# A change to a kernel

A Trainium2 kernel in raw Bass. Each change is traced through the code before it is run; then its result is given, and at the end why.

## The inputs

From the reference program:

~~~python
kernel_name = 'mk_recurrent_d2_jaxref_r8_1112e0'
~~~

The reference program's inputs, by name, type and shape:

~~~text
L0_attn_x: float32 [16, 256, 128]
L0_attn_W_qkv: float32 [384, 128]
L0_attn_W_out: float32 [128, 128]
L0_attn_b_out: float32 [128]
L0_ffn_gate_w: float32 [128, 8]
L0_ffn_w1: float32 [8, 128, 64]
L0_ffn_b1: float32 [8, 64]
L0_ffn_w2: float32 [8, 64, 128]
L0_ffn_b2: float32 [8, 128]
L1_attn_theta_K: float32 [128, 128]
L1_attn_theta_V: float32 [128, 128]
L1_attn_theta_Q: float32 [128, 128]
L1_attn_W0: float32 [128, 128]
L1_attn_b0: float32 [128]
L1_ffn_Wg: float32 [128, 8]
L1_ffn_W1: float32 [8, 128, 512]
L1_ffn_b1: float32 [8, 512]
L1_ffn_W2: float32 [8, 512, 128]
L1_ffn_b2: float32 [8, 128]
~~~

## The kernel

This version passes the check below. Parts that the changes do not touch are left out, as marked.

~~~python
from contextlib import ExitStack
import concourse.bass as bass
from concourse import mybir
F32 = mybir.dt.float32
BF16 = mybir.dt.bfloat16
I32 = mybir.dt.int32
U32 = mybir.dt.uint32
ALU = mybir.AluOpType
ACT = mybir.ActivationFunctionType
AX = mybir.AxisListType
P = 128
LN_EPS = 1e-5
# ... lines 13 to 26 left out
HALVES = 2
UNIT = HALVES * P
RING = 4
ROW = P + 2
COL_ID, COL_W = P, P + 1
CHOICES = 2
def two_block_kernel(nc, x, W_qkv, W_out, b_out, gate_w, w1_0, b1_0, w2_0, b2_0,
                     theta_K, theta_V, theta_Q, W0, b0, Wg, W1, b1, W2, b2, out):
    seqs, seq_len, D = x.shape
    E = gate_w.shape[1]
    HID0 = E * w1_0.shape[2]
    F = W1.shape[2]
    assert D == P and seq_len == 2 * P
    n_tiles = seqs * seq_len // P
    groups = n_tiles // TILES
    J0 = HID0 // P
# ... lines 43 to 56 stand in the diff
            return ctx.enter_context(nc.sbuf_tensor(name, shape, dt))
        def bank(name):
            return ctx.enter_context(nc.psum_tensor(name, [P, 512], F32))
        def sem(name):
            return ctx.enter_context(nc.semaphore(name))
        x_all = sb("x_all", [P, n_tiles, D])
        w1_all = sb("w1_all", [P, E, F])
        w2_all = sb("w2_all", [P, HT, D])
# ... lines 65 to 69 left out
        nat = sb("nat", [P, 8, P])
# ... lines 71 to 74 left out
        b2_all = sb("b2_all", [P, E, D])
# ... lines 76 to 85 left out
        b1T = sb("b1T", [P, HT + J0])
# ... lines 87 to 94 left out
        expert_of = sb("expert_of", [E, J0, P], BF16)
        before = sb("before", [P, P], BF16)
# ... lines 97 to 103 stand in the diff
        v4 = [sb(f"v4{b}", [P, TILES]) for b in range(2)]
        seed = [sb(f"seed{b}", [P, TILES], I32) for b in range(2)]
# ... lines 106 to 134 left out
        slot = [sb(f"slot_{i}", [P, CHOICES, TILES], U32) for i in range(2)]
        filled = sb("filled", [P, E])
        send = [[sb(f"send{i}_{c}", [P, TILES, ROW]) for c in range(CHOICES)] for i in range(2)]
        cnt_f = sb("cnt_f", [1, E])
# ... lines 139 to 145 stand in the diff
        nT = [sb(f"nT_{i}", [P, TILES, P]) for i in range(2)]
        qkT = [sb(f"qkT_{i}", [P, TILES, P]) for i in range(2)]
# ... lines 148 to 154 left out
        s1 = sb("s1", [P, n_tiles, D])
        ring = sb("ring", [P, RING, HALVES, ROW])
# ... lines 157 to 165 stand in the diff
        res_c = [w1_all[:, :, :].rearrange("p e (a d) -> p (e a) d", d=D), w2_all[:, :, :]]
        psA = [bank(f"psA{i}") for i in range(2)]
# ... lines 168 to 176 stand in the diff
        w_small = sem("w_small")
        w_l0 = sem("w_l0")
        w_l1 = sem("w_l1")
        consts = sem("consts")
        pool_order = sem("pool_order")
        prep_ps = sem("prep_ps")
        prep_sb = sem("prep_sb")
        prep_dve = sem("prep_dve")
        count_order = sem("count_order")
# ... lines 186 to 203 stand in the diff
            "kT_ps", "kT_ready", "qT_ps", "qT_ready", "n_ps", "n_ready", "qk_ps", "qk_ready",
            "cross_ps", "cross_ready", "res_ps", "res_ready",
            "qk_raw", "cross_raw", "res_raw", "s1_raw",
# ... lines 207 to 212 left out
            "u1_ps", "u1_ready", "res2_ps", "res2_ready", "u2_ps", "u2_ready", "o_ps",
            "s1_ready",
# ... lines 215 to 230 stand in the diff
        assert J0 == 4 and JOINS_C == 3 and LEVELS == 7
        PERIOD = (
            "C kT", "C landed", "C qT", "D half4", "A ln0", "B hid0 0", "C gram_q", "D join4",
            "A xt0", "C sel1", "C resid", "B hid0 1", "D half5", "C gram_n", "A lg0", "D join5",
            "B hid0 2", "A k", "C gram_x", "A sel0", "D turn", "B hid0 3", "C half1", "D half6",
# ... lines 236 to 242 stand in the diff
                    if stage in stages:
                        work(step, p - LAG[stage] if LAG[stage] else p, (par + LAG[stage]) % 2)
            period(0, 0, "A")
            period(1, 1, "AB")
            period(2, 0, "ABC")
            with eng.Fori(3, groups - 1, 2) as p:
                period(p, 1)
# ... lines 250 to 262 stand in the diff
            half = groups // 2
            sp.dma_start(x_all[:, 0:TILES, :], x_rows[:, 0:TILES, :]).then_inc(x_in[0], 16)
            for n, w in ((NAT_Q, W_qkv[0:D, :]), (NAT_K, W_qkv[D:2 * D, :]),
                         (NAT_V, W_qkv[2 * D:3 * D, :]), (NAT_OUT, W_out),
                         (NAT_TK, theta_K), (NAT_TV, theta_V), (NAT_TQ, theta_Q), (NAT_W0, W0)):
                sp.dma_start(nat[:, n, :], w).then_inc(w_small, 16)
            sp.dma_start(w1_l0[:, :, :], w1_0.rearrange("e d h -> d e h")).then_inc(w_l0, 16)
            sp.dma_start(w2_l0[:, :, :], w2_0.rearrange("e h d -> (e h) d")
                         .rearrange("(j p) d -> p j d", p=P)).then_inc(w_l0, 16)
            sp.dma_start(x_all[:, TILES:, :], x_rows[:, TILES:, :]).then_inc(x_in[1], 16)
# ... lines 273 to 302 stand in the diff
                    sp.dma_start(res_c[c][:, g * TILES:(g + 1) * TILES, :],
                                 results[at:at + GW, :].rearrange("(t p) d -> p t d", p=P)
                                 ).then_inc(res_in[g], 16)
            for g in range(groups):
                sp.wait_ge(S["x2_ready"], g + 1)
                sp.dma_start(out_rows[:, g * TILES:(g + 1) * TILES, :],
                             x_all[:, g * TILES:(g + 1) * TILES, :]).then_inc(S["x_out"], 16)
            sp.wait_ge(S["x_out"], 16 * groups)
        @block.gpsimd
        def _(pool):
            done = [0]
            def ordered(ins):
                ins.then_inc(pool_order, 1)
# ... lines 316 to 318 left out
            pool.affine_select(out=ident[:, :], in_=ident[:, :], compare_op=ALU.not_equal, fill=1.0,
                               base=0, pattern=[[-1, P]], channel_multiplier=1).then_inc(consts, 1)
            pool.memset(ones_row[:, :], 1.0)
            pool.memset(v0[:, :, D:D + 1], 1.0)
            for e in range(E):
                pool.memset(rank_w[:, :, e:e + 1], float(E - e))
            pool.memset(mask_x[:, 0::2, :], -RATE)
            pool.memset(mask_x[:, 1::2, :], 1.0)
            for e in range(E):
# ... lines 328 to 334 stand in the diff
            pool.memset(mask_q[:, :], 1.0)
            pool.memset(mask_lv[:, :, :], 0.0)
            ordered(pool.memset(expert_of[:, :, :], 0.0))
            pool.affine_select(out=mask_n[:, :], in_=mask_n[:, :], compare_op=ALU.is_gt, fill=0.0,
                               base=0, pattern=[[1, P]], channel_multiplier=-1)
            pool.affine_select(out=mask_q[:, :], in_=mask_q[:, :], compare_op=ALU.is_ge, fill=0.0,
# ... lines 341 to 349 stand in the diff
            for lv in range(LEVELS):
                b = 1 << lv
                odd = mask_lv[:, lv, :].rearrange("p (n a b) -> p n a b", a=2, b=b)[:, :, 1, :]
                ordered(pool.memset(odd, 1.0))
                ordered(pool.affine_select(out=odd, in_=odd, compare_op=ALU.is_ge, fill=0.0, base=0,
                                           pattern=[[-2 * b, P // (2 * b)], [0, b]],
                                           channel_multiplier=1))
                last = pool.affine_select(out=odd, in_=odd, compare_op=ALU.is_ge, fill=0.0,
                                          base=b - 1, pattern=[[2 * b, P // (2 * b)], [0, b]],
# ... lines 359 to 365 stand in the diff
                        wait_on(pool, n, g + 1)
                    pool.sem_inc(apart, 1)
                def four(m):
                    return m.unsqueeze(1).broadcast_to([P, TILES, P])
# ... lines 370 to 373 left out
                elif step == "landed" and not (isinstance(g, int) and g == 0):
                    pool.wait_ge(S["rows_sent"], g * GROUP_SENDS)
                    pool.sem_inc(S["rows_landed"], 1)
                elif step == "gram_q":
                    ready("qk_raw")
                    pool.tensor_tensor(qkT[par][:, :, :], raw[0][:, :, :], four(mask_q[:, :]),
                                       ALU.mult).then_inc(S["qk_ready"], 1)
                elif step == "gram_x":
                    ready("cross_raw")
                    pool.tensor_tensor(crossT[par][:, :, :], raw[1][:, :, :], mask_x[:, :, :],
                                       ALU.mult).then_inc(S["cross_ready"], 1)
                elif step == "resid":
                    ready("res_raw")
                    pool.tensor_tensor(res[par][:, :, :], res[par][:, :, :], four(cb0[:, :]),
                                       ALU.subtract).then_inc(S["res_ready"], 1)
                elif step == "rank":
                    ready("xn1_ready")
                    for c in range(CHOICES):
                        last = pool.tensor_copy(send[par][c][:, :, COL_ID:COL_ID + 1].bitcast(I32),
# ... lines 393 to 398 stand in the diff
                            pool.indirect_dma_start(
                                routed[:, :], bass.IndirectOffsetOnAxis(ap=slot[par][:, c, t:t + 1], axis=0),
                                send[par][c][:, t, :], None).then_inc(S["rows_sent"], 16)
                elif step == "att":
                    ready("s0_raw")
                    pool.tensor_tensor(s0[par][:, :, :], s0[par][:, :, :], four(bias_rows[:, 0, :]),
                                       ALU.add).then_inc(S["s0_ready"], 1)
                elif step == "out":
# ... lines 407 to 425 stand in the diff
                    pool.wait_ge(S["x2_ready"], g - 1)
                pool.wait_ge(S["s1_ready"], groups)
                pool.tensor_tensor(mix2[g % 2][:, :, :], s1[:, g * TILES:(g + 1) * TILES, :],
                                   res_c[0][:, g * TILES:(g + 1) * TILES, :],
                                   ALU.mult).then_inc(S["mix_ready"], 1)
# ... lines 431 to 442 left out
        def _(pe):
            mm = nc.tensor.matmul
            tr = nc.tensor.transpose
            pe.wait_ge(consts, 2)
# ... lines 447 to 454 left out
            mm(psB[0][:, 0:2 * D], ones_row[:, :], rows[:, :], start=True, stop=True).then_inc(prep_ps, 1)
# ... lines 456 to 459 left out
            mm(psB[1][:, 0:P], nat[:, NAT_V, :], woutT[:, :], start=True, stop=True)
            mm(psB[1][:, P:2 * P], nat[:, NAT_TK, :], w0T[:, :], start=True, stop=True)
# ... lines 462 to 467 stand in the diff
                def ready(name, per=1, k=1):
                    wait_on(pe, name, g * per + k)
                h, xT0, xT = g, xnT0[par], xnT1[par]
                if step == "xt0":
                    ready("xn0_ready")
                    wait_on(pe, "s0_raw", g)
# ... lines 474 to 493 left out
                elif step == "q":
                    ready("k0_ready")
                    mm(psA[0][:, :], wqT[:, :], xT0[:, :], start=True, stop=True).then_inc(S["q0_ps"], 1)
# ... lines 497 to 597 left out
                elif step.startswith("join"):
# ... lines 599 to 602 left out
                    if lv == JOINS_C + 1:
                        wait_on(pe, "s1_raw", g)
# ... lines 605 to 634 left out
                elif step == "out":
                    ready("u2_ready")
                    ready("qk_ready")
                    for t in range(TILES):
                        o = psD[1][:, col(t)]
                        mm(o, xT[:, col(t)], m_out[:, :], start=True, stop=False)
                        if t % 2:
# ... lines 642 to 672 stand in the diff
            f = nc.scalar.activation
# ... lines 674 to 680 left out
            f(b1T[:, :], psA[1][:, 3 * P:3 * P + HT + J0], ACT.Copy).then_inc(prep_sb, 1)
# ... lines 682 to 687 left out
            for n in range(2):
# ... lines 689 to 694 stand in the diff
                def ready(name, per=1, k=1):
                    wait_on(act, name, g * per + k)
                if step == "xt0":
                    ready("xt0_ps")
                    f(xnT0[par][:, :], psA[0][:, :], ACT.Copy).then_inc(S["xt0_ready"], 1)
                elif step == "v":
                    ready("v0_ps")
                    f(v0[:, :, 0:D], tiles(psA[1]), ACT.Copy).then_inc(S["v0_ready"], 1)
                elif step == "kv":
                    ready("kv0_ps")
                    f(kv0[:, :, :], psA[1][:, :].rearrange("p (s d) -> p s d", s=2)[:, :, 0:D + 1],
                      ACT.Copy).then_inc(S["kv0_ready"], 1)
# ... lines 707 to 711 left out
                elif step == "selT":
                    ready("selT_ps")
                    f(selT[par][:, :], psA[0][0:E, :], ACT.Copy)
                    f(selT_b[par][:, :], psA[0][0:E, :], ACT.Copy).then_inc(S["selTb_ready"], 1)
                elif step == "att":
# ... lines 717 to 720 left out
                    last.then_inc(S["s0_raw"], 1)
                elif step.startswith("hid0"):
                    j = int(step[4:])
                    ready("hid0_ps", J0, j + 1)
                    f(h0T[:, j, :], psB[0][:, :], ACT.Gelu,
                      bias=b1T[:, HT + j:HT + j + 1]).then_inc(S["gelu0_ready"], 1)
# ... lines 727 to 735 left out
                elif step == "xt1":
                    ready("xt1_ps")
                    f(xnT1[par][:, :], psB[1][:, :], ACT.Copy).then_inc(S["xt1_ready"], 1)
                elif step == "kT":
                    ready("kT_ps")
                    f(kT[:, :], psC[0][:, :], ACT.Copy).then_inc(S["kT_ready"], 1)
                elif step == "qT":
                    ready("qT_ps")
                    f(qT[:, :], psC[1][:, :], ACT.Copy).then_inc(S["qT_ready"], 1)
                elif step == "gram_q":
                    ready("one_ready")
                    ready("qk_ps")
                    f(raw[0][:, :, :], tiles(psC[1]), ACT.Copy, bias=1.0).then_inc(S["qk_raw"], 1)
                elif step == "gram_x":
                    ready("cross_ps")
                    f(raw[1][:, :, :], tiles(psC[0]), ACT.Copy, bias=1.0).then_inc(S["cross_raw"], 1)
                elif step == "resid":
                    ready("res_ps")
                    f(res[par][:, :, :], tiles(psC[1]), ACT.Copy).then_inc(S["res_raw"], 1)
                elif step.startswith("half"):
# ... lines 756 to 758 left out
                    f(pn[c][:, :, :], tiles((psC, psD)[c][0]), ACT.Copy).then_inc(S[f"p{lv}_ready"], 1)
# ... lines 760 to 767 left out
                    f(upd[:, 1::2, :], tiles(psD[0])[:, 0:2, :], ACT.Copy).then_inc(S["u2_ready"], 1)
                elif step == "out":
                    ready("o_ps")
# ... lines 771 to 790 stand in the diff
                    act.wait_ge(S["x2_ready"], g - 1)
                f(th1[g % 2][:, :, :], res_c[0][:, g * TILES:(g + 1) * TILES, :], ACT.Tanh,
                  scale=0.5).then_inc(S["silu1_ready"], 1)
        @block.vector
# ... lines 795 to 800 stand in the diff
                    dve.wait_ge(S[s], value)
                dve.sem_inc(apart, 1)
            dve.wait_ge(prep_dve, 1)
            v.tensor_tensor(m_res[:, :], tvT[:, :], psB[1][:, P:2 * P], ALU.subtract).then_inc(prep_dve, 1)
            dve.wait_ge(prep_dve, 2)
            v.tensor_scalar(m_res[:, :], m_res[:, :], RATE, None, ALU.mult).then_inc(prep_sb, 1)
# ... lines 807 to 814 stand in the diff
                return ap.unsqueeze(2).broadcast_to([P, TILES, E])
            def layer_norm(b, h, link, to):
# ... lines 817 to 833 left out
                if b == 1:
                    wait_on(dve, "rows_landed", h - 1)
# ... lines 836 to 839 left out
            def shifted(b, ps, link, h):
                G = gates[b]
# ... lines 842 to 844 left out
                v.tensor_tensor(d, lg, bc(G["m4"][:, :]), ALU.subtract).then_inc(S[f"lg{b}_read"], 1)
                wait_on(dve, f"lg{b}_read", h + 1)
                v.tensor_scalar(d, d, EXP_FLOOR, None, ALU.max).then_inc(S[f"d{b}_ready"], 1)
            def two_largest(b, link, h):
                G = gates[b]
                d, tie, first, d2 = (G[n][:, :, :] for n in ("d_lg", "tie", "first", "d2"))
# ... lines 851 to 861 left out
            def softmax(b, link, h):
                G = gates[b]
# ... lines 864 to 871 left out
            def work(step, g, par):
# ... lines 873 to 891 left out
                elif step == "tok0":
                    softmax(0, in_a, g)
                    G = gates[0]
# ... lines 895 to 918 left out
                elif step == "mix0":
# ... lines 920 to 927 left out
                    v.scalar_tensor_tensor(xg, mix[:, :, :], 0.5, xg, ALU.mult,
                                           ALU.add).then_inc(S["x1_ready"], 1)
# ... lines 930 to 939 left out
                elif step == "pw1":
                    softmax(1, in_c, g)
                    G = gates[1]
# ... lines 943 to 950 left out
                    v.tensor_tensor(pw[:, :, :], ex, bc(m4), ALU.mult).then_inc(S["pw_ready"], 1)
                    ready("pw_ready")
                    v.tensor_tensor(pick[:, 0], G["first"][:, :, :], pw[:, :, :], ALU.mult)
# ... lines 954 to 956 left out
                elif step == "rank":
                    G = gates[1]
# ... lines 959 to 964 left out
                    v.tensor_tensor(pick[:, 2], G["first"][:, :, :], place[:, :, :], ALU.mult)
                    in_c(v.tensor_tensor(pick[:, 3], G["tie"][:, :, :], place[:, :, :], ALU.mult))
                    for c in range(CHOICES):
                        last = v.tensor_reduce(slot_f[:, c, :], pick[:, 2 + c], AX.X, ALU.add)
# ... lines 969 to 974 stand in the diff
                                           ALU.add, ALU.mult).then_inc(S["n_ready"], 1)
                    wait_apart(g + 1, "one_ready", "n_ready")
                    v.copy_predicated(xinvT[par][:, :, :], four(mask_lv[:, 0, :].bitcast(I32)),
# ... lines 978 to 990 left out
                elif step == "cross":
                    ready("res2_ps")
                    v.tensor_tensor(res2[:, :, :], tiles(psD[1])[:, 0:2, :], res[par][:, 1::2, :],
# ... lines 994 to 1045 stand in the diff
                dve.wait_ge(S["mix_ready"], g + 1)
                dve.wait_ge(S["silu1_ready"], g + 1)
                v.scalar_tensor_tensor(m, th1[g % 2][:, :, :], 1.0, m, ALU.add,
                                       ALU.mult).then_inc(count_order, 1)
                dve.wait_ge(count_order, counted[0] + g + 1)
                v.scalar_tensor_tensor(x_all[:, ts, :], m, 0.5, x_all[:, ts, :], ALU.mult,
                                       ALU.add).then_inc(S["x2_ready"], 1)
            for g in range(groups):
                ts = slice(g * TILES, (g + 1) * TILES)
                dve.wait_ge(res_in[g], 16 * CHOICES)
                v.tensor_tensor(res_c[0][:, ts, :], res_c[0][:, ts, :], res_c[1][:, ts, :],
                                ALU.add).then_inc(S["sum_ready"], 1)
# ... lines 1058 to 1083 left out
~~~

## The check

Each version is built for the chip and then run in the instruction-level simulator with its race detector on. The run must end, and the outputs must be finite and agree with the reference within bounds. A version can fail by a data race, a semaphore race, a deadlock, NaN or inf, wrong values, a read of memory that it has not written, or a refusal by the build. The simulator fills memory that was never written with NaN and refuses most reads of bytes that still belong to an earlier tile.

## Change 1, to the kernel above

~~~diff
--- before.py
+++ after.py
@@ -43,14 +43,15 @@
     JF = F // P
     HT = E * JF
     tokens = n_tiles * P
-    REGION = tokens + UNIT
+    REGION = tokens + 2 * UNIT
+    FILLINGS = 3
     GROUP_SENDS = 16 * CHOICES * TILES
     GW = TILES * P
     RATE = 2.0 * LR / D
     x_rows = x.rearrange("s (h p) d -> p (s h) d", p=P)
     out_rows = out.rearrange("s (h p) d -> p (s h) d", p=P)
     routed = nc.dram_tensor("routed", (E * REGION, ROW), F32, kind="Internal").ap()
-    results = nc.dram_tensor("results", (CHOICES * tokens + UNIT, D), F32, kind="Internal").ap()
+    results = nc.dram_tensor("results", (CHOICES * tokens + 2 * FILLINGS * UNIT, D), F32, kind="Internal").ap()
     ctx = ExitStack()
     with ctx:
         def sb(name, shape, dt=F32):
@@ -97,7 +98,7 @@
         ones_b = sb("ones_b", [P, P], BF16)
         region0 = sb("region0", [P, E])
         ids = sb("ids", [P, CHOICES, n_tiles], I32)
-        fill = sb("fill", [P, HALVES, ROW])
+        fill = sb("fill", [P, 2, HALVES, ROW])
         rank_w = sb("rank_w", [P, TILES, E])
         stats = [sb(f"stats{b}", [P, TILES, 6]) for b in range(2)]
         mv = [sb(f"mv{b}", [P, TILES, 2]) for b in range(2)]
@@ -139,7 +140,7 @@
         cnt_i = sb("cnt_i", [1, E], I32)
         units_i = sb("units_i", [1, E], I32)
         bound_f = sb("bound_f", [1, E + 1])
-        table = sb("table", [1, 2 * E + 1], I32)
+        table = sb("table", [1, 2 * E + 2], I32)
         kT = sb("kT", [P, GW])
         qT = sb("qT", [P, GW])
         raw = [sb(f"raw{i}", [P, TILES, P]) for i in range(2)]
@@ -157,9 +158,9 @@
         xu = sb("xu", [P, HALVES, D])
         xuT = sb("xuT", [P, UNIT])
         h1T = h0T[:, 0:JF, 0:UNIT]
-        yb = sb("yb", [P, HALVES, D])
-        yw = sb("yw", [P, HALVES, D])
-        y_to = sb("y_to", [P, HALVES], U32)
+        yw = nat[:, 0:2 * HALVES, :].rearrange("p (i a) d -> p i a d", i=2)
+        yb = nat[:, 2 * HALVES:3 * HALVES, :]
+        y_to = sb("y_to", [P, 2, HALVES], U32)
         y_wt = sb("y_wt", [P, HALVES])
         th1 = [hg0T[:, i, :].rearrange("p (t d) -> p t d", t=TILES) for i in range(2)]
         mix2 = [hg0T[:, 2 + i, :].rearrange("p (t d) -> p t d", t=TILES) for i in range(2)]
@@ -168,9 +169,8 @@
         psB = [bank(f"psB{i}") for i in range(2)]
         psC = [bank(f"psC{i}") for i in range(2)]
         psD = [bank(f"psD{i}") for i in range(2)]
-        psH = [*psA, *psB]
-        psX = psC[0]
-        psY = psC[1]
+        psH = psA
+        psX, psY = psB
         def tiles(ps):
             return ps[:, :].rearrange("p (t d) -> p t d", t=TILES)
         x_in = [sem(f"x_in{i}") for i in range(2)]
@@ -186,18 +186,21 @@
         apart = sem("apart")
         table_ready = sem("table_ready")
         fill_in = sem("fill_in")
+        prefilled = sem("prefilled")
+        ring_given = sem("ring_given")
+        all_landed = sem("all_landed")
         res_in = [sem(f"res_in{g}") for g in range(groups)]
         order = {st: sem(f"order_{st}") for st in "ABC"}
         S = {n: sem(n) for n in (
             "stats0_ready", "stats1_ready", "xn0_ready", "xt0_ps", "xt0_ready", "k0_ps", "k0_ready", "v0_ps", "v0_ready", "q0_ps",
             "q0_ready", "lg0_ps", "lg0_read", "d0_ready", "tanh0_ready", "sel0_ready", "sel_ready", "kv0_ps",
-            "kv0_ready", "att_ps", "z0_ready", "s0_raw", "s0_ready", "selT_ps", "selT_ready", "selTb_ready",
+            "kv0_ready", "att_ps", "z0_ready", "s0_raw", "s0_ready", "selT_ps", "selTb_ready",
             "hid0_ps",
             "gelu0_ready",
             "selb_ps",
             "hg0_ready",
             "y0_ps", "gg0_ready", "silu0_ready", "x1_ready", "xn1_ready", "xt1_ps", "xt1_ready",
-            "lg1_ps", "lg1_read", "sel1_ready", "d1_ready", "tanh1_ready", "pw_ready", "rank_ps", "rank_read",
+            "lg1_ps", "lg1_read", "sel1_ready", "d1_ready", "tanh1_ready", "pw_ready", "rank_ps",
             "slots_ready", "copy_sent",
             "rows_sent",
             "rows_landed",
@@ -215,16 +218,19 @@
             "unit_in",
             "ring_free",
             "xu_ready", "xuT_ps", "xuT_ready",
-            "hid_ps", "gelu_ready",
-            "y_ps",
+            "hid_ps",
+            "gelu_ready",
+            "h1_free",
             "yb_ready",
             "yw_ready",
-            "y_sent",
+            "y_sent0", "y_sent1",
             "y_landed",
             "sum_ready", "mix_ready", "silu1_ready", "x2_ready", "x_out",
         )}
         SEEDED = {"s0_raw": 1, "s1_raw": 1, "lg1_read": 1, f"xinvT{JOINS_C}_ready": 1,
-                  "rows_landed": 2}
+                  "rows_landed": 2,
+                  "yb_ready": 1, "y_landed": 2, "unit_in": 1, "ring_free": RING, "h1_free": JF,
+                  "gelu_ready": JF}
         def wait_on(eng, name, value):
             eng.wait_ge(S[name], value + SEEDED.get(name, 0))
         LAG = {"A": 0, "B": 1, "C": 2, "D": 3}
@@ -236,7 +242,17 @@
             "C pw1", "A q", "C join1", "D join6", "A tok0", "B y0", "C rank", "B mix0", "C half2",
             "D u1", "A v", "D cross", "C join2", "A kv", "D u2", "A selT", "D out", "B ln1",
             "C half3", "A att", "C join3", "B xt1", "B lg1")
-        def first_pass(eng, work):
+        CLOSE = (
+            "C kT", "C landed", "C sel1", "C qT", "D half4", "C gram_n", "C pw1", "D join4", "C gram_q",
+            "C rank", "D half5", "C resid", "C gram_x", "D join5", "C half1", "D turn", "C join1",
+            "D half6", "C half2", "D join6", "C join2", "D u1", "C half3", "D cross", "C join3",
+            "D u2", "E half4", "D out",
+            "U first", "U hid 0", "E join4", "U gelu 0", "U hid 1", "E half5", "U out 0", "E join5",
+            "U hid 2", "E turn", "U out 1", "E half6", "U hid 3", "E join6", "U out 2", "E u1",
+            "U hid 4", "E cross", "U out 3", "E u2", "U hid 5", "E out", "U out 4", "U hid 6",
+            "U out 5", "U hid 7", "U out 6")
+        assert E == 8
+        def first_pass(eng, work, unit_work):
             def period(p, par, stages="ABCD"):
                 for entry in PERIOD:
                     stage, step = entry.split(" ", 1)
@@ -250,13 +266,28 @@
                 period(p + 1, 0)
             period(groups - 1, 1)
             period(groups, 0, "BCD")
-            period(groups + 1, 1, "CD")
-            period(groups + 2, 0, "D")
-        MAX_UNITS = (CHOICES * tokens) // UNIT + E
+            for entry in CLOSE:
+                stage, step = entry.split(" ", 1)
+                if stage == "U":
+                    what, *k = step.split()
+                    unit_work(what, *map(int, k))
+                else:
+                    g = groups - 2 if stage == "D" else groups - 1
+                    work(step, g, g % 2)
+        MAX_UNITS = (CHOICES * tokens) // UNIT + 2 * E
         def unit_bounds(eng):
             eng.wait_ge(table_ready, 1)
-            return [eng.value_load(table[0:1, e:e + 1], min_val=0, max_val=MAX_UNITS)
+            return [eng.value_load(table[0:1, e:e + 1], min_val=E, max_val=MAX_UNITS)
                     for e in range(E + 1)]
+        def other_units(eng, hid, out):
+            bounds = unit_bounds(eng)
+            for e in range(E):
+                hid(bounds[e], e)
+                out(bounds[e] - 1, e - 1 if e else E - 1, e)
+                with eng.Fori(bounds[e] + 1, bounds[e + 1]) as u:
+                    hid(u, e)
+                    out(u - 1, e, e)
+            out(bounds[E] - 1, E - 1, None)
         block = ctx.enter_context(nc.Block())
         @block.sync
         def _(sp):
@@ -273,30 +304,41 @@
             sp.dma_start(w1_all[:, :, :], W1.rearrange("e d f -> d e f")).then_inc(w_l1, 16)
             sp.dma_start(w2_all[:, :, :], W2.rearrange("e f d -> (e f) d")
                          .rearrange("(k p) d -> p k d", p=P)).then_inc(w_l1, 16)
-            sp.sem_inc(S["unit_in"], 1)
+            sp.wait_ge(consts, 2)
+            for e in range(E):
+                sp.dma_start(routed[e * REGION:e * REGION + 2 * UNIT, :]
+                             .rearrange("(n p) d -> p n d", p=P),
+                             ring[:, 2 * (e % 2):2 * (e % 2) + 2, :, :]
+                             .rearrange("p r a d -> p (r a) d")).then_inc(prefilled, 16)
+            sp.wait_ge(prefilled, 16 * E)
+            sp.sem_inc(ring_given, 1)
+            sp.sem_inc(S["unit_in"], SEEDED["unit_in"])
             bounds = unit_bounds(sp)
+            free = [sp.value_load(table[0:1, E + 1 + e:E + 2 + e], min_val=e * REGION,
+                                  max_val=e * REGION + tokens) for e in range(E)]
             wait_on(sp, "rows_landed", groups)
             for e in range(E):
-                free = sp.value_load(table[0:1, E + 1 + e:E + 2 + e], min_val=e * REGION,
-                                     max_val=e * REGION + tokens)
-                sp.dma_start(routed[bass.ds(free, UNIT), :].rearrange("(a p) d -> p a d", p=P),
-                             fill[:, :, :]).then_inc(fill_in, 16)
+                sp.dma_start(routed[bass.ds(free[e], UNIT), :].rearrange("(a p) d -> p a d", p=P),
+                             fill[:, e % 2, :, :]).then_inc(fill_in, 16)
             sp.wait_ge(fill_in, 16 * E)
             def load_unit(u, row):
-                sp.wait_ge(S["unit_in"], u * 16 + 1)
+                wait_on(sp, "unit_in", u * 16)
                 sp.sem_inc(apart, 1)
-                sp.wait_ge(S["ring_free"], u + 1)
+                wait_on(sp, "ring_free", u - RING + 1)
                 sp.dma_start(ring[:, bass.ds(u % RING, 1), :, :].rearrange("p r a d -> p (r a) d"),
                              routed[bass.ds(row, UNIT), :].rearrange("(a p) d -> p a d", p=P)
                              ).then_inc(S["unit_in"], 16)
             for e in range(E):
+                load_unit(e, e * REGION)
+            for e in range(E):
                 with sp.Fori(bounds[e], bounds[e + 1]) as u:
-                    load_unit(u, nc.s_assert_within((u - bounds[e]) * UNIT + e * REGION,
-                                                    e * REGION, e * REGION + tokens))
+                    load_unit(u, nc.s_assert_within((u - bounds[e] + 1) * UNIT + e * REGION,
+                                                    e * REGION, e * REGION + tokens + UNIT))
             load_unit(bounds[E], 0)
-            sp.wait_ge(S["unit_in"], bounds[E] * 16 + 17)
-            sp.wait_ge(S["y_landed"], bounds[E] + 1)
+            load_unit(bounds[E] + 1, 0)
+            wait_on(sp, "unit_in", (bounds[E] + 2) * 16)
             sp.sem_inc(apart, 1)
+            sp.wait_ge(all_landed, 1)
             for g in range(groups):
                 for c in range(CHOICES):
                     at = c * tokens + g * GW
@@ -328,7 +370,8 @@
                 pool.memset(region0[:, e:e + 1], float(e * REGION))
             pool.memset(ones_b[:, :], 1.0)
             pool.memset(before[:, :], 1.0)
-            pool.memset(fill[:, :, :], 0.0)
+            pool.memset(fill[:, :, :, :], 0.0)
+            pool.memset(ring[:, :, :, :], 0.0)
             for c in range(CHOICES):
                 pool.iota(ids[:, c, :], pattern=[[P, n_tiles]], base=c * tokens, channel_multiplier=1)
             pool.memset(mask_n[:, :], -RATE)
@@ -341,9 +384,14 @@
                                base=0, pattern=[[1, P]], channel_multiplier=-1)
             pool.affine_select(out=before[:, :], in_=before[:, :], compare_op=ALU.is_gt, fill=0.0,
                                base=0, pattern=[[1, P]], channel_multiplier=-1)
-            for a in range(HALVES):
-                pool.iota(fill[:, a, COL_ID:COL_ID + 1].bitcast(I32), pattern=[[0, 1]],
-                          base=CHOICES * tokens + a * P, channel_multiplier=1)
+            ringed = ring[:, :, :, :]
+            for parity in range(2):
+                for n in range(FILLINGS):
+                    for a in range(HALVES):
+                        at = (fill[:, parity, a, COL_ID:COL_ID + 1] if n == 0 else
+                              ringed[:, 2 * parity + n - 1, a, COL_ID:COL_ID + 1])
+                        pool.iota(at.bitcast(I32), pattern=[[0, 1]], channel_multiplier=1,
+                                  base=CHOICES * tokens + ((parity * FILLINGS + n) * HALVES + a) * P)
             eo = expert_of[:, :, :].rearrange("e j (a h) -> e (j a) h", h=HID0 // E)
             pool.affine_select(out=eo, in_=eo, compare_op=ALU.not_equal, fill=1.0,
                                base=0, pattern=[[-1, E], [0, HID0 // E]], channel_multiplier=1)
@@ -359,7 +407,7 @@
                                           channel_multiplier=-1)
             last.then_inc(consts, 1)
             pool.sem_inc(S["rows_landed"], SEEDED["rows_landed"])
-            pool.sem_inc(S["y_landed"], 1)
+            pool.sem_inc(S["y_landed"], SEEDED["y_landed"])
             def work(step, g, par):
                 def ready(*names):
                     for n in names:
@@ -393,6 +441,8 @@
                                                 ids[:, c, group].unsqueeze(2))
                     pool.tensor_copy(send[par][1][:, :, 0:D],
                                      send[par][0][:, :, 0:D]).then_inc(S["copy_sent"], 1)
+                    if isinstance(g, int) and g == 0:
+                        pool.wait_ge(ring_given, 1)
                     ready("copy_sent", "slots_ready")
                     for t in range(TILES):
                         for c in range(CHOICES):
@@ -407,19 +457,32 @@
                     ready("s1_raw")
                     pool.tensor_tensor(s1[:, group, :], s1[:, group, :],
                                        four(bias_rows[:, 1, :]), ALU.add).then_inc(S["s1_ready"], 1)
-            first_pass(pool, work)
-            pool.wait_ge(S["rows_sent"], groups * GROUP_SENDS)
-            pool.sem_inc(S["rows_landed"], 1)
-            bounds = unit_bounds(pool)
-            with pool.Fori(0, bounds[E]) as u:
+            def send_results(u, par):
                 pool.wait_ge(S["yw_ready"], u + 1)
                 pool.sem_inc(apart, 1)
                 for a in range(HALVES):
                     pool.indirect_dma_start(
-                        results[:, :], bass.IndirectOffsetOnAxis(ap=y_to[:, a:a + 1], axis=0),
-                        yw[:, a, :], None).then_inc(S["y_sent"], 16)
-                pool.wait_ge(S["y_sent"], (u + 1) * (16 * HALVES))
-                pool.sem_inc(S["y_landed"], 1)
+                        results[:, :], bass.IndirectOffsetOnAxis(ap=y_to[:, par, a:a + 1], axis=0),
+                        yw[:, par, a, :], None).then_inc(S[f"y_sent{par}"], 16)
+                if not (isinstance(u, int) and u == 0):
+                    pool.wait_ge(S[f"y_sent{1 - par}"], (u + par) * (8 * HALVES))
+                    pool.sem_inc(S["y_landed"], 1)
+            def unit_work(what, k=0):
+                if what == "first":
+                    pool.wait_ge(S["rows_sent"], groups * GROUP_SENDS)
+                    pool.sem_inc(S["rows_landed"], 1)
+                elif what == "out":
+                    send_results(k, k % 2)
+            first_pass(pool, work, unit_work)
+            send_results(E - 1, 1)
+            pool.wait_ge(table_ready, 1)
+            pairs_end = pool.value_load(table[0:1, 2 * E + 1:2 * E + 2], min_val=E,
+                                        max_val=MAX_UNITS + 1)
+            with pool.Fori(E, pairs_end, 2) as u:
+                send_results(u, 0)
+                send_results(u + 1, 1)
+            pool.wait_ge(S["y_sent1"], pairs_end * (8 * HALVES))
+            pool.sem_inc(all_landed, 1)
             for g in range(groups):
                 pool.wait_ge(S["sum_ready"], g + 1)
                 if g >= 2:
@@ -462,6 +525,7 @@
             mm(psB[1][:, 2 * P:3 * P], nat[:, NAT_TQ, :], w0T[:, :], start=True, stop=True).then_inc(prep_ps, 1)
             pe.wait_ge(prep_sb, 5)
             pe.wait_ge(w_l0, 32)
+            pe.sem_inc(S["h1_free"], SEEDED["h1_free"])
             def col(t):
                 return slice(t * P, (t + 1) * P)
             def work(step, g, par):
@@ -642,31 +706,39 @@
                             mm(o, crossT[par][:, t, :], upd[:, t - 1, :], start=False, stop=False)
                         last = mm(o, qkT[par][:, t, :], upd[:, t, :], start=False, stop=True)
                     last.then_inc(S["o_ps"], 1)
-            first_pass(pe, work)
-            pe.wait_ge(w_l1, 32)
-            bounds = unit_bounds(pe)
-            wait_on(pe, "s1_raw", groups)
             def turn(u):
                 pe.wait_ge(S["xu_ready"], u + 1)
                 for a in range(HALVES):
                     last = tr(psX[:, a * P:(a + 1) * P], xu[:, a, :], ident[:, :])
                 last.then_inc(S["xuT_ps"], 1)
-            turn(0)
-            for e in range(E):
-                with pe.Fori(bounds[e], bounds[e + 1]) as u:
-                    pe.wait_ge(S["xuT_ready"], u + 1)
-                    for j in range(JF):
-                        mm(psH[j][:, 0:UNIT], w1_all[:, e, j * P:(j + 1) * P], xuT[:, :],
-                           start=True, stop=True).then_inc(S["hid_ps"], 1)
-                    turn(u + 1)
-                    pe.wait_ge(S["yb_ready"], u + 1)
+            def hid(u, e):
+                pe.wait_ge(S["xuT_ready"], u + 1)
+                for j in range(JF):
+                    if j % 2 == 0:
+                        wait_on(pe, "gelu_ready", (u - 1) * JF + j + 2)
+                    last = mm(psH[j // 2][:, (j % 2) * UNIT:(j % 2 + 1) * UNIT],
+                              w1_all[:, e, j * P:(j + 1) * P], xuT[:, :], start=True, stop=True)
+                    if j % 2:
+                        last.then_inc(S["hid_ps"], 1)
+                turn(u + 1)
+            def out(u, f, e):
+                wait_on(pe, "yb_ready", u)
+                for k in range(JF):
+                    wait_on(pe, "gelu_ready", u * JF + k + 1)
                     for a in range(HALVES):
-                        for k in range(JF):
-                            if a == 0:
-                                pe.wait_ge(S["gelu_ready"], u * JF + k + 1)
-                            last = mm(psY[:, a * P:(a + 1) * P], h1T[:, k, a * P:(a + 1) * P],
-                                      w2_all[:, e * JF + k, :], start=(k == 0), stop=(k == JF - 1))
-                    last.then_inc(S["y_ps"], 1)
+                        last = mm(psY[:, a * P:(a + 1) * P], h1T[:, k, a * P:(a + 1) * P],
+                                  w2_all[:, f * JF + k, :], start=(k == 0), stop=(k == JF - 1))
+                    last.then_inc(S["h1_free"], 1)
+            def unit_work(what, k=0):
+                if what == "first":
+                    pe.wait_ge(w_l1, 32)
+                    turn(0)
+                elif what == "hid":
+                    hid(k, k)
+                elif what == "out":
+                    out(k, k, None)
+            first_pass(pe, work, unit_work)
+            other_units(pe, hid, out)
         @block.scalar
         def _(act):
             load_small(act)
@@ -689,6 +761,7 @@
                 f(b2_all[:, n * E // 2:(n + 1) * E // 2, :], tiles(psC[n]), ACT.Copy)
             f(wvo[:, :], psB[1][:, 0:P], ACT.Copy)
             f(m_out[:, :], psB[1][:, 2 * P:3 * P], ACT.Copy).then_inc(prep_dve, 1)
+            act.sem_inc(S["gelu_ready"], SEEDED["gelu_ready"])
             act.sem_inc(S["s0_raw"], SEEDED["s0_raw"])
             act.sem_inc(S["s1_raw"], SEEDED["s1_raw"])
             def work(step, g, par):
@@ -771,20 +844,31 @@
                     act.sem_inc(apart, 1)
                     f(s1[:, bass.ds(g * TILES, TILES), :], tiles(psD[1]),
                       ACT.Copy).then_inc(S["s1_raw"], 1)
-            first_pass(act, work)
-            bounds = unit_bounds(act)
             def turned(u):
                 act.wait_ge(S["xuT_ps"], u + 1)
                 f(xuT[:, :], psX[:, 0:UNIT], ACT.Copy).then_inc(S["xuT_ready"], 1)
-            turned(0)
-            for e in range(E):
-                with act.Fori(bounds[e], bounds[e + 1]) as u:
-                    for j in range(JF):
-                        n = e * JF + j
-                        act.wait_ge(S["hid_ps"], u * JF + j + 1)
-                        f(h1T[:, j, :], psH[j][:, 0:UNIT], ACT.Gelu,
-                          bias=b1T[:, n:n + 1]).then_inc(S["gelu_ready"], 1)
-                    turned(u + 1)
+            def gelus(u, e):
+                for j in range(JF):
+                    n = e * JF + j
+                    if j % 2 == 0:
+                        act.wait_ge(S["hid_ps"], u * (JF // 2) + j // 2 + 1)
+                    wait_on(act, "h1_free", (u - 1) * JF + j + 1)
+                    f(h1T[:, j, :], psH[j // 2][:, (j % 2) * UNIT:(j % 2 + 1) * UNIT], ACT.Gelu,
+                      bias=b1T[:, n:n + 1]).then_inc(S["gelu_ready"], 1)
+            def out(u, f, e):
+                if e is not None:
+                    gelus(u + 1, e)
+            def unit_work(what, k=0):
+                if what == "first":
+                    turned(0)
+                elif what == "hid":
+                    turned(k + 1)
+                elif what == "gelu":
+                    gelus(0, 0)
+                elif what == "out":
+                    gelus(k + 1, k + 1)
+            first_pass(act, work, unit_work)
+            other_units(act, lambda u, e: turned(u + 1), out)
             for g in range(groups):
                 act.wait_ge(S["sum_ready"], g + 1)
                 if g >= 2:
@@ -795,6 +879,11 @@
         def _(dve):
             v = nc.vector
             links = dict.fromkeys("ABC", 0)
+            counted = [0]
+            def then(ins):
+                ins.then_inc(count_order, 1)
+                counted[0] += 1
+                dve.wait_ge(count_order, counted[0])
             CHAIN = {"A": CHAIN_A, "B": CHAIN_B, "C": CHAIN_C}
             def wait_apart(value, *signals):
                 for s in signals:
@@ -807,8 +896,8 @@
             dve.wait_ge(consts, 2)
             dve.sem_inc(S["lg1_read"], SEEDED["lg1_read"])
             dve.sem_inc(S[f"xinvT{JOINS_C}_ready"], SEEDED[f"xinvT{JOINS_C}_ready"])
-            dve.sem_inc(S["yb_ready"], 1)
-            dve.sem_inc(S["ring_free"], RING)
+            dve.sem_inc(S["yb_ready"], SEEDED["yb_ready"])
+            dve.sem_inc(S["ring_free"], SEEDED["ring_free"])
             v.tensor_copy(filled[:, :], region0[:, :]).then_inc(prep_dve, 1)
             dve.wait_ge(prep_dve, 3)
             def bc(ap):
@@ -969,6 +1058,8 @@
                     in_c(last)
                     v.tensor_copy(slot[par][:, :, :], slot_f[:, :, :]).then_inc(S["slots_ready"], 1)
                     assert links["C"] == CHAIN_C, links
+                    if isinstance(g, int) and g == groups - 1:
+                        make_table()
                 elif step == "gram_n":
                     ready("n_ps")
                     v.scalar_tensor_tensor(nT[par][:, :, :], tiles(psC[0]), 1.0, four(mask_n[:, :]),
@@ -994,52 +1085,61 @@
                                     ALU.add).then_inc(S["res2_ready"], 1)
             dve.wait_ge(x_in[0], 16)
             dve.wait_ge(x_in[1], 16)
-            first_pass(dve, work)
-            counted = [0]
-            def then(ins):
-                ins.then_inc(count_order, 1)
-                counted[0] += 1
-                dve.wait_ge(count_order, counted[0])
-            then(v.tensor_tensor(cnt_f[:, :], filled[0:1, :], region0[0:1, :], ALU.subtract))
-            then(v.tensor_scalar(cnt_i[:, :], cnt_f[:, :], float(UNIT - 1), None, ALU.add))
-            then(v.tensor_scalar(units_i[:, :], cnt_i[:, :], UNIT.bit_length() - 1, None,
-                                 ALU.logical_shift_right))
-            then(v.tensor_scalar(cnt_f[:, :], units_i[:, :], 1.0, None, ALU.max))
-            then(v.memset(bound_f[:, 0:1], 0.0))
-            for e in range(E):
-                then(v.tensor_tensor(bound_f[:, e + 1:e + 2], bound_f[:, e:e + 1],
-                                     cnt_f[:, e:e + 1], ALU.add))
-            v.tensor_copy(table[:, E + 1:2 * E + 1], filled[0:1, :])
-            v.tensor_copy(table[:, 0:E + 1], bound_f[:, :]).then_inc(table_ready, 1)
-            bounds = unit_bounds(dve)
+            def make_table():
+                then(v.tensor_tensor(cnt_f[:, :], filled[0:1, :], region0[0:1, :], ALU.subtract))
+                then(v.tensor_scalar(cnt_i[:, :], cnt_f[:, :], float(UNIT - 1), None, ALU.add))
+                then(v.tensor_scalar(units_i[:, :], cnt_i[:, :], UNIT.bit_length() - 1, None,
+                                     ALU.logical_shift_right))
+                then(v.tensor_scalar(cnt_f[:, :], units_i[:, :], 2.0, -1.0, ALU.max, ALU.add))
+                then(v.memset(bound_f[:, 0:1], float(E)))
+                for e in range(E):
+                    then(v.tensor_tensor(bound_f[:, e + 1:e + 2], bound_f[:, e:e + 1],
+                                         cnt_f[:, e:e + 1], ALU.add))
+                then(v.tensor_scalar(units_i[:, 0:1], bound_f[:, E:E + 1], 1.0, None, ALU.add))
+                v.tensor_scalar(table[:, 2 * E + 1:2 * E + 2], units_i[:, 0:1], 1, 1,
+                                ALU.logical_shift_right, ALU.logical_shift_left)
+                v.tensor_copy(table[:, E + 1:2 * E + 1], filled[0:1, :])
+                v.tensor_copy(table[:, 0:E + 1], bound_f[:, :]).then_inc(table_ready, 1)
             def take(u):
-                dve.wait_ge(S["unit_in"], u * 16 + 17)
+                wait_on(dve, "unit_in", u * 16 + 16)
                 v.tensor_scalar(xu[:, :, :],
                                 ring[:, bass.ds(u % RING, 1), :, 0:D].rearrange("p r a d -> p (r a) d"),
                                 1.0, None, ALU.mult).then_inc(S["xu_ready"], 1)
-            take(0)
-            for e in range(E):
-                with dve.Fori(bounds[e], bounds[e + 1]) as u:
-                    dve.wait_ge(S["xuT_ps"], u + 1)
-                    take(u + 1)
-                    dve.wait_ge(S["y_ps"], u + 1)
-                    v.tensor_tensor(yb[:, :, :], psY[:, 0:UNIT].rearrange("p (a d) -> p a d", a=HALVES),
-                                    b2_all[:, e, :].unsqueeze(1).broadcast_to([P, HALVES, D]),
-                                    ALU.add).then_inc(S["yb_ready"], 1)
-                    dve.wait_ge(S["y_landed"], u + 1)
-                    at = ring[:, bass.ds(u % RING, 1), :, :]
-                    v.tensor_scalar(y_to[:, :].unsqueeze(2),
-                                    at[:, :, :, COL_ID:COL_ID + 1].bitcast(I32)
-                                    .rearrange("p r a d -> p (r a) d"), 0.0, None, ALU.add)
-                    v.tensor_scalar(y_wt[:, :].unsqueeze(2), at[:, :, :, COL_W:COL_W + 1]
-                                    .rearrange("p r a d -> p (r a) d"), 1.0, None,
-                                    ALU.mult).then_inc(S["ring_free"], 1)
-                    dve.wait_ge(S["ring_free"], u + 1 + RING)
-                    dve.wait_ge(S["yb_ready"], u + 2)
-                    for a in range(HALVES):
-                        last = v.tensor_scalar(yw[:, a, :], yb[:, a, :], y_wt[:, a:a + 1], None,
-                                               ALU.mult)
-                    last.then_inc(S["yw_ready"], 1)
+            def take_ahead(u):
+                dve.wait_ge(S["xuT_ps"], u + 2)
+                take(u + 2)
+            def results_of(u, f):
+                wait_on(dve, "h1_free", (u + 1) * JF)
+                v.tensor_tensor(yb[:, :, :], psY[:, 0:UNIT].rearrange("p (a d) -> p a d", a=HALVES),
+                                b2_all[:, f, :].unsqueeze(1).broadcast_to([P, HALVES, D]),
+                                ALU.add).then_inc(S["yb_ready"], 1)
+                wait_on(dve, "y_landed", u - 1)
+                at = ring[:, bass.ds(u % RING, 1), :, :]
+                mine = bass.ds(u % 2, 1)
+                v.tensor_scalar(y_to[:, mine, :].rearrange("p r a -> p (r a)").unsqueeze(2),
+                                at[:, :, :, COL_ID:COL_ID + 1].bitcast(I32)
+                                .rearrange("p r a d -> p (r a) d"), 0.0, None, ALU.add)
+                v.tensor_scalar(y_wt[:, :].unsqueeze(2), at[:, :, :, COL_W:COL_W + 1]
+                                .rearrange("p r a d -> p (r a) d"), 1.0, None,
+                                ALU.mult).then_inc(S["ring_free"], 1)
+                wait_on(dve, "ring_free", u + 1)
+                wait_on(dve, "yb_ready", u + 1)
+                for a in range(HALVES):
+                    last = v.tensor_scalar(yw[:, mine, a, :], yb[:, a:a + 1, :], y_wt[:, a:a + 1],
+                                           None, ALU.mult)
+                last.then_inc(S["yw_ready"], 1)
+            def unit_work(what, k=0):
+                if what == "first":
+                    take(0)
+                    dve.wait_ge(S["xuT_ps"], 1)
+                    take(1)
+                elif what == "hid":
+                    take_ahead(k)
+                elif what == "out":
+                    results_of(k, k)
+            first_pass(dve, work, unit_work)
+            other_units(dve, lambda u, e: take_ahead(u), lambda u, f, e: results_of(u, f))
+            dve.sem_inc(S["yw_ready"], 1)
             def finish(g):
                 ts = slice(g * TILES, (g + 1) * TILES)
                 m = mix2[g % 2][:, :, :]
~~~

### Trace

1. Hunks in order.
- Sizes: `REGION` grows by one `UNIT`, and `results` gains 6 filler units.
- `fill` is doubled by parity, and `table` gets one more entry.
- `yw` and `yb` become views of `nat`. `y_to` is doubled.
- `psH = psA` and `psX, psY = psB` replace the six banks used before.
- Semaphores: `prefilled`, `ring_given`, `all_landed`, `h1_free` and `y_sent0/1` are added; `y_ps`, `selT_ready` and `rank_read` go. New seeds are added.
- `CLOSE` replaces the last two periods and interleaves units 0 to 7.
- `MAX_UNITS`, `unit_bounds` and `other_units` are changed or added.
- SP: prefill from `ring`, and new load order.
- Pool: ring memset and iota, paired result sends.
- PE, ACT, DVE: unit bodies split into hid, out, gelus, take and results.
- DVE: the table is built after the last rank, and one `sem_inc` is added on `yw_ready`.

2. Table and unit numbering. Units 0..7 are the first unit of each expert. `bound_f[0]=8`, and each expert adds `max(units,2)-1`. For counts 0, 100, 300 and 600 the units are 0, 1, 2 and 3, so the extras are 1, 1, 1 and 2. Extra loads start at `(u - bounds[e] + 1) * UNIT + e * REGION`, the second unit. With count 0 both units come from the 512 prefilled rows. With count 300 the fill covers rows 300..555, past row 511. Every loaded row has therefore been written. The largest extra offset, `tokens + UNIT`, plus one unit ends at `REGION`. In bounds.

3. Can filler ids repeat among scatters in flight? The ids are `((parity*3+n)*2+a)*P`, distinct across parity, n and a. The fill's 256 rows span at most two consecutive units of one expert with disjoint ids. Adjacent experts differ in parity, and unit 7 is followed by expert 0. `wait_on(dve, "y_landed", u - 1)` keeps at most two units in flight. No collision.

4. Prefill order. SP waits `consts` 2, sends 8 DMAs, waits 128 on `prefilled`, and then increments `ring_given`. Pool waits for that before the scatter of group 0. The fill DMAs follow `rows_landed`, and the ring loads come after all of these on SP. `nat` is read by PE in preparation, long before the DVE writes `yw`, and the yw and yb views use disjoint rows 0..3 and 4..5. Those accesses are ordered.

5. Ring trips. Unit 4 needs `ring_free` 4-4+1+4=5, one result. Unit 7 needs 8, that is results 0..3; the DVE takes unit 7 in `U hid 5`, which stands after `U out 3`. Unit 8 needs results 0..4, and `U hid 6` follows `U out 4`. The last load, total+1, needs total-2 frees. No cycle.

6. Hidden layer. `hid(0)` waits `gelu_ready` for -4+2+4=2 and then 4; the ACT seed is JF=4. `hid(1)` waits 6 and 8, so the bank pair has been read first. ACT waits `hid_ps` at `2u+1` and `2u+2`, after both halves of a bank are written. `h1_free` for gelu (u,j) needs `u*JF+j+1` with the seed, so PE has finished reading slice j of unit u-1. Each half of a `psA` bank is one closed matmul with start and stop, so the second start clearing bits loses nothing there. `turn(u+1)` writes `psX` after `xuT_ready` u+1, when ACT has read it. These waits hold.

7. Sends. Unit 1 waits `y_sent0` 32, unit 2 waits `y_sent1` 32, and unit 3 waits `y_sent0` 64. Each parity's semaphore carries one unit's two DMAs at a time. With an odd total, the dummy send repeats the rows of unit total-2, which are unchanged.

8. The odd case is served by `dve.sem_inc(S["yw_ready"], 1)`, directly after `last.then_inc(S["yw_ready"], 1)` with no wait between. The Trainium skill's PSUM page says a sequencer-only increment can fire while an earlier engine instruction is still in flight. Could Pool's wait for `yw_ready >= total` be met by it? Value total-1 plus this increment gives total before the last `yw` write completes. Nothing printed excludes that. It is a possible semaphore race, depending on how the checker treats a same-engine `sem_inc`. It stays open as a secondary risk.

9. Output accumulation in PE `out`. The removed loop had `a` outside and `k` inside. The new one is `for k in range(JF):` around `for a in range(HALVES):`, with `mm(psY[:, a * P:(a + 1) * P], ..., start=(k == 0), stop=(k == JF - 1))`. `psY` is `psB[1]`, one 512-column fp32 bank of 2 KiB. Both halves write all 128 partitions, so they share bank and quadrants.
By hand for unit 0:
- k=0, a=0, start: columns 0..127 are written, bits set.
- k=0, a=1, start: the page on PSUM says such a matmul clears the bits of the whole bank in the quadrants it writes, data kept. The bits of columns 0..127 are now clear; columns 128..255 are written and set.
- k=1, a=0, no start: bits clear, so the partial product of k=0 is overwritten and the bits are set.
- k=1, a=1: bits set, so it adds.
- k=2 and k=3 add in both halves.
Half 0 ends as the sum over k=1..3, without the first 128 hidden channels; half 1 is complete.

10. Does anything restore the lost term? `results_of` adds only `b2_all` to `psY`, multiplies by `y_wt` and stores `yw`. PE matmuls run in program order, so no schedule avoids the clear. No memset precedes the group, and start is set on both first matmuls. A middle unit and the last unit go through the same `out`, so every unit's first 128 rows lose a quarter of the second layer's contraction. Those include real token rows, since each region is filled from row 0.

11. Remaining places. `CLOSE` keeps psC and psD for stages C, D and E, while A and B have finished with psA and psB. `turn(0)` waits `xu_ready`, which comes after earlier DVE work. The bank used by `rank_ps` and several waits of stages C and D are in left-out lines; the verdict does not rest on them.

12. Weighing. By the page on PSUM, step 9 on a chip is certain on every schedule: finite numbers, no error raised, half of the rows missing one of four terms. Step 8 is possible but depends on the checker's view of a same-engine increment. The forecast is that the run ends and the outputs disagree with the reference, with a semaphore race as the runner-up.

Verdict before the run: it gives wrong values (chance of passing: 9 in 100).

### Result

The version failed with a data race.

~~~text
PsumBankConflict: PSUM bank conflict (core 0): PE WRITE(psD0) and the earlier Activation READ(psD0) both use PSUM bank 6, partitions 0-31, and nothing orders them: the earlier instruction is Activation instruction #302 and engine PE is only synchronized with Activation instructions through #301.
Prior Instruction I-4179 : ACT Activation wait:S[u2_ps]>=7 out=[dt.float32@upd_set+128:[[512, 128], [256, 2], [1, 128]]] in=[dt.float32@psD0_set:[[512, 128], [1, 256]], 0, 1, 0] func=ActivationFunctionType.Copy  update:S[u2_ready]++1
Current Instruction I-2676 :  PE Matmult wait:S[xinv3_ready]>=8 out=[dt.float32@psD0_set:[[512, 128], [1, 128]]] in=[dt.float32@xinv_1_set:[[512, 128], [1, 128]], dt.float32@nT_1_set:[[512, 128], [1, 128]]] start_tensor_calc=True stop_tensor_calc=True tile_size=(128, 128) tile_position=(0, 0) 
~~~

## Trying a fix

The message names two accesses to `psD0`: an ACT copy into `upd` that waits `u2_ps` 7, and a later PE matmul from `xinv_1` and `nT_1` that waits `xinv3_ready` 8. The first is the copy of "D u2" for the last group but one; the second is likely "E half4" for the last group. `CLOSE` lists "D u2", "E half4", "D out". PE waits `u2_ready` only in "out", so it can write the bank before the copy has read it. `PERIOD` puts "D out" before the next "D half4". PE needs that wait first, so the two entries swap; no new semaphore is needed. Behind it stand steps 9 and 8: each half of `psY` must close before the other starts, and the extra `yw_ready` count must follow the last real one.

~~~diff
--- before.py
+++ after.py
@@ -247,5 +247,5 @@
             "C rank", "D half5", "C resid", "C gram_x", "D join5", "C half1", "D turn", "C join1",
             "D half6", "C half2", "D join6", "C join2", "D u1", "C half3", "D cross", "C join3",
-            "D u2", "E half4", "D out",
+            "D u2", "D out", "E half4",
             "U first", "U hid 0", "E join4", "U gelu 0", "U hid 1", "E half5", "U out 0", "E join5",
             "U hid 2", "E turn", "U out 1", "E half6", "U hid 3", "E join6", "U out 2", "E u1",
@@ -289,4 +289,5 @@
                     out(u - 1, e, e)
             out(bounds[E] - 1, E - 1, None)
+            return bounds[E]
         block = ctx.enter_context(nc.Block())
         @block.sync
@@ -724,10 +725,12 @@
             def out(u, f, e):
                 wait_on(pe, "yb_ready", u)
-                for k in range(JF):
-                    wait_on(pe, "gelu_ready", u * JF + k + 1)
-                    for a in range(HALVES):
+                for a in range(HALVES):
+                    for k in range(JF):
+                        if a == 0:
+                            wait_on(pe, "gelu_ready", u * JF + k + 1)
                         last = mm(psY[:, a * P:(a + 1) * P], h1T[:, k, a * P:(a + 1) * P],
                                   w2_all[:, f * JF + k, :], start=(k == 0), stop=(k == JF - 1))
-                    last.then_inc(S["h1_free"], 1)
+                        if a == HALVES - 1:
+                            last.then_inc(S["h1_free"], 1)
             def unit_work(what, k=0):
                 if what == "first":
@@ -1139,5 +1142,6 @@
                     results_of(k, k)
             first_pass(dve, work, unit_work)
-            other_units(dve, lambda u, e: take_ahead(u), lambda u, f, e: results_of(u, f))
+            units = other_units(dve, lambda u, e: take_ahead(u), lambda u, f, e: results_of(u, f))
+            dve.wait_ge(S["yw_ready"], units)
             dve.sem_inc(S["yw_ready"], 1)
             def finish(g):
~~~

After the swap PE has waited `u2_ready` in "D out" before "E half4" writes `psD0`. `h1_free` still rises JF times a unit, now in the second half's pass, and ACT needs only the previous unit's counts, so no cycle arises. DVE's `yw_ready` wait equals the number of units it has finished. The main risk is another ordering in `CLOSE` or the unit loops that rests on left-out lines and was hidden by the early stop. Chance of passing: 77 in 100.

The patched version failed with a data race.

~~~text
RaceCondition: Single-core race (core 0)
WRITE(nat) without proper synchronization with prior op READ(nat) which is DVE instruction #1088, but this WRITE is only synchronized with DVE instructions through #1087.
Prior Instruction I-7014 : DVE TensorScalarPtr wait:S[yb_ready]>=3 out=[dt.float32@nat_set+256:[[1024, 128], [1, 128]]] in=[dt.float32@nat_set+512:[[1024, 128], [1, 128]], dt.float32@y_wt_set:[[2, 128], [1, 1]]] op0=AluOpType.mult reverse0=False op1=AluOpType.bypass reverse1=False apply_transpose=False is_tensor_scalar_addr=False is_scalar_tensor_tensor=False is_tensor_tensor_scan=False negate_second_output=False 
Current Instruction I-7023 : DVE TensorTensor wait:S[h1_free]>=16 out=[dt.float32@nat_set+512:[[1024, 128], [1, 256]]] in=[dt.float32@psB1_set:[[512, 128], [1, 256]], dt.float32@b2_all_set+256:[[1024, 128], [0, 2], [1, 128]]] op=AluOpType.add  update:S[yb_ready]++1
~~~

### A second try, on top of the first

The run no longer reports `psD0`; the first fault is gone and another that it hid now shows. The prior DVE instruction, #1088, waits `yb_ready` 3: with the seed it is the `yw` multiply of `results_of(1)`, half 0, reading `yb` at `nat` offset 512. The current one waits `h1_free` 16, seed 4, so it is the add of `results_of(2)`, which overwrites `yb`. DVE is synchronized only through #1087. PE's product for unit 2 follows `yb_ready` of unit 1 and `turn(3)`, which waits for `take(3)`; both precede the multiplies. The old loop's `turn(u + 1)` followed a take after them; taking two units ahead lost that. `y_wt` is reused with the same gap. Waiting for `yw_ready` at the end of `results_of` covers both buffers, every unit.

~~~diff
--- before.py
+++ after.py
@@ -1132,4 +1132,5 @@
                                            None, ALU.mult)
                 last.then_inc(S["yw_ready"], 1)
+                wait_apart(u + 1, "yw_ready")
             def unit_work(what, k=0):
                 if what == "first":
~~~

Each unit adds one count to `yw_ready`, so waiting for u + 1 right after unit u needs nothing from another engine and cannot deadlock. Both multiplies, including half 0 before the counted one, are then done before `yb` or `y_wt` is written again. The earlier wait ahead of the extra count becomes redundant but harmless. The remaining risk is a further ordering fault later in the run, in the dynamic loops or the dummy send. Chance of passing: 77 in 100.

The patched version passed the check.

The run confirms that all the mends pass together, though not on a chip. The first try's two `CLOSE` entries and the second's wait cure both races; the `psY` order and the wait before the extra count were tested by no run alone.

On PE, "E half4" now stands behind "D out" and its waits. `h1_free` now rises only in the second half's pass. A wait before the write of `yb` would leave the next take free of it.

The second try stops one turn short: `CLOSE` has "U hid 3" before "U out 2", so unit 2's product also follows `turn(4)` and `take(4)`. `take(4)` stands in "U hid 2", ahead of "U out 1", so it too precedes the multiplies. "`y_wt` is reused with the same gap" is false from unit 2 on: Pool raises `y_landed` only after waiting `yw_ready`. "E half4", and that PE waits `u2_ready` nowhere else, lean on left-out lines.

## Why change 1 failed

Two engines' accesses to one PSUM bank and quadrant need an order: the message and the Trainium skill's PSUM page both say so. `PERIOD` gave it before the change, with "D out" ahead of the next "D half4".

For `yb` the second run gives the rule: program order on DVE alone does not order a write after an earlier read.

On a chip the first overlap could raise `PSUM_COLLISION` and spoil the copy (not run there).

The trace in hindsight. Step 11 fell short. It says "`CLOSE` keeps psC and psD for stages C, D and E" without asking what orders stage E's first write to `psD[0]` after stage D's last read of that bank.

No step asks what orders one unit's write of the single `yb` after the previous unit's reads of it. Steps 3 and 7 follow the sends and the landings, which come after that buffer, and step 4 looks only at its rows in `nat`.

Step 12 forecasts wrong values, but the data race comes first: "E half4" precedes "U out 0" in PE's stream.

Step 9's clearing of the written bits agrees with the Trainium skill's PSUM page, but the first run stopped before it, and both later runs had the loops already turned round. Step 8's early increment was likewise never tried unmended. The patched version mends both places.

Step 1 miscounts one size: `results` had one filler unit and now has `2 * FILLINGS` = 6, so it gains five.

To carry over. When a change reorders or compresses a pipeline's stage list, check for each PSUM bank that a wait which orders the previous reader, directly or through another engine, still comes before the next write in the writer's own stream, including where a new stage reuses an older stage's bank. Do the same for each single SBUF buffer when work is taken further ahead: a wait that once ordered its reuse may now point at an earlier instruction.
